# A change to a kernel

A Trainium2 kernel in raw Bass. Each change is traced through the code before it is run; then its result is given, and at the end why.

## The inputs

From the reference program:

~~~python
kernel_name = 'mk_gnn_resnorm_d4_gnn_r8_a2a342'
~~~

The reference program's inputs, by name, type and shape:

~~~text
x: float32 [6250, 256]
src: int32 [100000]
dst: int32 [100000]
edge_attr_64: float32 [100000, 64]
edge_type_8: int32 [100000]
node_type_4: int32 [6250]
L0_gnn_Wk: float32 [4, 256, 256]
L0_gnn_bk: float32 [4, 256]
L0_gnn_Wq: float32 [4, 256, 256]
L0_gnn_bq: float32 [4, 256]
L0_gnn_Wv: float32 [4, 256, 256]
L0_gnn_bv: float32 [4, 256]
L0_gnn_Wa: float32 [4, 256, 256]
L0_gnn_ba: float32 [4, 256]
L0_gnn_rel_att: float32 [8, 8, 32, 32]
L0_gnn_rel_msg: float32 [8, 8, 32, 32]
L0_gnn_rel_pri: float32 [8, 8]
L0_gnn_skip: float32 [4]
L1_gnn_W0: float32 [256, 256]
L1_gnn_a_src0: float32 [4, 64]
L1_gnn_a_dst0: float32 [4, 64]
L1_gnn_b0: float32 [256]
L1_gnn_W1: float32 [256, 256]
L1_gnn_a_src1: float32 [4, 64]
L1_gnn_a_dst1: float32 [4, 64]
L1_gnn_b1: float32 [256]
L2_gnn_W: float32 [320, 256]
L2_gnn_b: float32 [256]
L2_gnn_gamma: float32 [256]
L2_gnn_beta: float32 [256]
L3_gnn_weight: float32 [8, 256, 256]
L3_gnn_gamma: float32 [256]
L3_gnn_beta: float32 [256]
~~~

## The kernel

This version passes the check below. Parts that the changes do not touch are left out, as marked.

~~~python
from contextlib import ExitStack
import concourse.bass as bass
from concourse import mybir
fp32 = mybir.dt.float32
i32 = mybir.dt.int32
bf16 = mybir.dt.bfloat16
ALU = mybir.AluOpType
ACT = mybir.ActivationFunctionType
AX = mybir.AxisListType
P = 128
N, E = 6250, 100000
D = 256
TYPES, RELS, HEADS = 4, 8, 8
DK = D // HEADS
GHEADS = 4
GHID = D // GHEADS
DE = 64
T = -(-N // P)
# ... lines 19 to 21 left out
J = C
S = -(-(C + T) // 8) * 8
CB = -(-C // P)
SH = S // 2
GW = 4
WAYS = 4
HROW = D + 8
BIG = 1e30
ds = bass.ds
# ... lines 31 to 41 left out
def col(ap2, w):
    return ap2.unsqueeze(2).to_broadcast([ap2.shape[0], ap2.shape[1], w])
def grouped(eng, groups, body, last=0, ways=2):
    turns = max(1, (groups - last) // ways)
    for kk in range(min(ways, groups)):
        body(kk, kk, 0)
    if turns > 1:
        with eng.Fori(1, turns) as i:
            for g in range(ways):
                body(i * ways + g, g, i)
    for kk in range(ways * turns, groups):
        body(kk, kk % ways, kk // ways)
def after(k, count):
    return not isinstance(k, int) or k >= count
def before(k, end):
    return not isinstance(k, int) or k < end
# ... lines 58 to 68 left out
def segmented_scan(nc, k, ctx, name, items, step_op, join_op, init):
    Q = len(items)
    sb = lambda n, s: ctx.enter_context(nc.sbuf_tensor(f"{name}_{n}", s, fp32))
    last = sb("last", [P, 2, Q])
# ... lines 73 to 75 left out
    ps = ctx.enter_context(nc.psum_tensor(f"{name}_ps", [P, 512], fp32))
    s_last = (k.semaphore(f"{name}_s_last"))
    s_turned = (k.semaphore(f"{name}_s_turned"))
# ... lines 79 to 118 left out
        sem = lambda n: (k.semaphore(n))
# ... lines 120 to 131 left out
def plan_steps(nc, k):
    with ExitStack() as ctx:
        sb = lambda n, s, d=fp32: ctx.enter_context(nc.sbuf_tensor(n, s, d))
        sem = lambda n: (k.semaphore(n))
# ... lines 136 to 140 left out
        before = sb("p_before", [P, CB, S])
# ... lines 142 to 145 left out
        ps = ctx.enter_context(nc.psum_tensor("p_ps", [P, 2, 512], fp32))
        s_in, s_iota, s_ch, s_before, s_sum, s_z = (sem("p_" + n) for n in
# ... lines 148 to 195 left out
def to_steps(nc, k, name, source, width, picked, integer):
    with ExitStack() as ctx:
        sem = lambda n: (k.semaphore(f"{name}_{n}"))
# ... lines 199 to 201 left out
        if integer:
            rows = ctx.enter_context(nc.sbuf_tensor(name + "_rows", [P, CB, P * width], fp32))
        ps = ctx.enter_context(nc.psum_tensor(name + "_ps", [P, 4, 512], fp32))
        s_zero, s_in, s_rows, s_out, s_kept, s_ch = (sem(n) for n in ("zero", "in", "rows", "out", "kept", "ch"))
# ... lines 206 to 214 left out
        def _(dve):
# ... lines 216 to 220 left out
            for n, (q, out, add) in enumerate(picked):
                dve.wait_ge(s_out, n + 1)
                half = ps[:, 2 * (n % 2):2 * (n % 2) + 2, 0:SH]
# ... lines 224 to 226 left out
        def _(pe):
# ... lines 228 to 231 left out
            for n, (q, _, _) in enumerate(picked):
# ... lines 233 to 241 left out
                ins.then_inc(s_out, 1)
def steps_of_graph(nc, k):
    to_steps(nc, k, "ts_src", k.src.rearrange("(c p) -> c p", p=P), 1, [(0, k.src_step[:], 0.0)], True)
    with ExitStack() as ctx:
# ... lines 246 to 248 left out
        sem = lambda n: (k.semaphore(n))
        s_ch, s_ps = sem("sg_ch"), sem("sg_ps")
        ps = ctx.enter_context(nc.psum_tensor("sg_ps", [P, 2, 512], fp32))
# ... lines 252 to 266 left out
def sort_positions(nc, k):
    with ExitStack() as ctx:
        sb = lambda n, s, d=fp32: ctx.enter_context(nc.sbuf_tensor("so_" + n, s, d))
        sem = lambda n: (k.semaphore("so_" + n))
        vals = sb("vals", [P, 5, J])
        same = sb("same", [P, 2, J])
        hot = sb("hot", [P, RELS + 1, J])
# ... lines 274 to 278 left out
        s_in, s_ch, s_iota, s_out = sem("in"), sem("ch"), sem("iota"), sem("out")
# ... lines 280 to 286 left out
        def _(pool):
            pool.iota(hot[:, RELS, :], [[1, J]], 0, J, allow_small_or_imprecise_dtypes=True).then_inc(s_iota, 1)
# ... lines 289 to 326 left out
def scatter_sorted(nc, k, ctx):
    sb = lambda n, s, d=fp32: ctx.enter_context(nc.sbuf_tensor("sc_" + n, s, d))
    sem = lambda n: (k.semaphore("sc_" + n))
# ... lines 330 to 334 left out
    groups, rest = J // GW, J % GW
# ... lines 336 to 340 left out
    def pool_part():
        pool = nc.gpsimd
        pool.memset(edge[:], -1.0).then_inc(s_edge, 1)
        def write(kk, g, turn, n=GW):
            if after(kk, 2):
                pool.wait_ge(s_wrote[g], turn * (16 * GW))
            pool.tensor_copy(at[:, g, 0:n], k.position[:, ds(kk * GW, n)])
            pool.tensor_copy(row[:, g, 0:n, :], k.rows[:, ds(kk * GW, n), :]).then_inc(s_staged, 1)
# ... lines 349 to 352 left out
                                        row[:, g, q, :], None).then_inc(s_wrote[g], 16)
        grouped(pool, groups, write)
        write(groups, groups % 2, groups // 2, rest)
        turns = [(groups + 1 - g) // 2 for g in range(2)]
        for g in range(2):
            extra = 16 * rest if groups % 2 == g else 0
            pool.wait_ge(s_wrote[g], 16 * GW * turns[g] + extra)
# ... lines 360 to 365 stand in the diff
        sem = lambda n: (k.semaphore("ht_" + n))
        scatter_sp, scatter_pool = scatter_sorted(nc, k, ctx)
        w = sb("w", [P, 2 * TYPES, FQ])
        bias = sb("bias", [TYPES, FQ])
        rel_w = sb("rel_w", [P, 2, 2, RELS, P])
        pri = sb("pri", [P, RELS, HEADS])
        xt = sb("xt", [P, 2, D])
        s_xt = [sem(f"xt{g}") for g in range(2)]
        xm = sb("xm", [P, 2, TYPES, D])
        hot = sb("hot", [P, 2, TYPES])
        xT = sb("xT", [P, 2, 2 * TYPES, P])
        maskT = sb("maskT", [TYPES, 2, P])
        q_out = sb("q_out", [P, 2, D])
        kv = sb("kv", [P, 2, 2 * D])
# ... lines 380 to 389 stand in the diff
        s_qout = [sem(f"qout{g}") for g in range(2)]
        s_relout = [sem(f"relout{g}") for g in range(2)]
        block = ctx.enter_context(nc.Block())
        def rel_piece(g, m):
            kind, half, rh = m // 4, (m // 2) % 2, m % 2
            return rel_out[:, g, kind, 4 * rh:4 * rh + 4, half * P:(half + 1) * P]
        @block.gpsimd
# ... lines 397 to 399 left out
        def _(sp):
            def load(u, g, turn):
                if after(u, 2):
                    sp.wait_ge(s_xm, u - 1)
                sp.dma_start(xt[:, g, :], k.x[ds(u * P, P), :]).then_inc(s_xt[g], 16)
# ... lines 405 to 408 left out
            for n, (wt, bt) in enumerate(((k.L0_Wk, k.L0_bk), (k.L0_Wv, k.L0_bv), (k.L0_Wq, k.L0_bq))):
                sp.dma_start(w[:, :, n * D:(n + 1) * D], wt.rearrange("t (h i) o -> i (t h) o", i=P)).then_inc(s_w, 16)
                sp.dma_start(bias[:, n * D:(n + 1) * D], bt).then_inc(s_w, 16)
            sp.wait_ge(s_zero, 1)
            for m, mat in enumerate((k.L0_rel_att, k.L0_rel_msg)):
                for h in range(HEADS):
                    b = DK * (h % 4)
                    sp.dma_start(rel_w[b:b + DK, m, h // 4, :, b:b + DK],
                                 mat[:, h, :, :].rearrange("r d e -> d r e")).then_inc(s_w, 16)
            sp.dma_start(pri[:], k.L0_rel_pri.partition_broadcast(P)).then_inc(s_w, 16)
            scatter_sp()
            def store(u, g, turn):
                if before(u, T - 2):
                    load(u + 2, g, turn + 1)
                sp.wait_ge(s_q, u + 1)
                sp.dma_start(k.q_table[ds(u * P, P), :], q_out[:, g, :]).then_inc(s_qout[g], 16)
                sp.wait_ge(s_even, u * 4 + 4)
                sp.wait_ge(s_odd, u * 4 + 4)
# ... lines 427 to 434 left out
        def _(dve):
# ... lines 436 to 442 left out
            dve.wait_ge(s_w, 16 * (6 + 2 * HEADS + 1))
# ... lines 444 to 448 left out
            def mask(u, g, turn):
                if after(u, 2):
                    dve.wait_ge(s_turn, u - 1)
                dve.wait_ge(s_xt[g], turn * 16 + 16)
                v.tensor_copy(hot[:, g, :], k.type_mask[:, ds(u, 1), :].squeeze(1))
                for t in range(TYPES):
                    ins = v.tensor_scalar(xm[:, g, t, :], xt[:, g, :],
                                          k.type_mask[:, ds(u, 1), t:t + 1].squeeze(1), None, ALU.mult)
                ins.then_inc(s_xm, 1)
            mask(0, 0, 0)
            def tile(u, g, turn):
                if before(u, T - 1):
                    mask(u + 1, 1 - g, turn + g)
                if before(u, T):
                    dve.wait_ge(s_qkv, u + 1)
                    if after(u, 2):
                        dve.wait_ge(s_kvT, u - 1)
                    v.tensor_copy(kv[:, g, :], p_qkv[:, 0, :]).then_inc(s_kv, 1)
                if after(u, 1):
                    o = 1 - g
                    if after(u, 3):
# ... lines 470 to 476 stand in the diff
            def copy(o, i):
                return nc.scalar.activation(o, i, ACT.Copy)
            def turned(u, g):
# ... lines 480 to 486 stand in the diff
            turned(0, 0)
            def tile(u, g, turn):
                if before(u, T):
                    act.wait_ge(s_qkv, u + 1)
                    if after(u, 2):
                        act.wait_ge(s_qout[g], turn * 16)
                    copy(q_out[:, g, :], p_qkv[:, 1, 0:D]).then_inc(s_q, 1)
                if before(u, T - 1):
                    turned(u + 1, 1 - g)
                if after(u, 1):
                    o = 1 - g
                    if after(u, 3):
# ... lines 499 to 505 stand in the diff
                        act.wait_ge(s_rel, u * 8 - 8)
                    copy(kvT[:, g, :, :], p_kvT[:].rearrange("p (c n) -> p c n", n=P)).then_inc(s_kvTs, 1)
            grouped(act, T + 1, tile, last=2)
        @block.tensor
        def _(pe):
            mm, tr = nc.tensor.matmul, nc.tensor.transpose
            def turn_x(u, g):
# ... lines 513 to 523 stand in the diff
                if before(u, T):
                    pe.wait_ge(s_xT, u + 1)
                    if after(u, 1):
                        pe.wait_ge(s_q, u)
                        pe.wait_ge(s_kv, u)
                    for lo, hi in ((0, 512), (512, FQ)):
                        o = p_qkv[:, lo // 512, 0:hi - lo]
                        for c in range(2 * TYPES):
                            mm(o, xT[:, g, c, :], w[:, c, lo:hi], start=(c == 0), stop=False)
                        ins = mm(o, maskT[:, g, :], bias[:, lo:hi], start=False, stop=True)
                    ins.then_inc(s_qkv, 1)
                if before(u, T - 1):
                    turn_x(u + 1, 1 - g)
                if after(u, 1):
# ... lines 538 to 547 stand in the diff
                    pe.wait_ge(s_kv, u + 1)
                    if after(u, 1):
                        pe.wait_ge(s_kvTs, u)
                    for c in range(4):
                        ins = tr(p_kvT[:, c * P:(c + 1) * P], kv[:, g, c * P:(c + 1) * P], k.ident[:])
                    ins.then_inc(s_kvT, 1)
            grouped(pe, T + 1, tile, last=2)
def place_rows(nc, k):
    blocks = -(-S // P)
    with ExitStack() as ctx:
        sem = lambda n: k.semaphore("pr_" + n)
        turned = ctx.enter_context(nc.sbuf_tensor("pr_turned", [P, blocks, P], fp32))
        ps = ctx.enter_context(nc.psum_tensor("pr_ps", [P, 2, 512], fp32))
        s_turn, s_kept, s_out = sem("turn"), sem("kept"), sem("out")
        block = ctx.enter_context(nc.Block())
        last = S - (blocks - 1) * P
        @block.tensor
        def _(pe):
            for b in range(blocks):
                n = P if b < blocks - 1 else last
                ins = nc.tensor.transpose(ps[0:n, b // 4, (b % 4) * P:(b % 4 + 1) * P], k.place[:, b * P:b * P + n], k.ident[:])
            ins.then_inc(s_turn, 1)
        @block.vector
        def _(dve):
            dve.wait_ge(s_turn, 1)
            nc.vector.tensor_copy(turned[:, 0:4, :], ps[:, 0, :].rearrange("p (b n) -> p b n", n=P))
            nc.vector.tensor_copy(turned[:, 4:blocks - 1, :], ps[:, 1, 0:(blocks - 5) * P].rearrange("p (b n) -> p b n", n=P))
            nc.vector.tensor_copy(turned[0:last, blocks - 1, :], ps[0:last, 1, (blocks - 5) * P:(blocks - 4) * P]).then_inc(s_kept, 1)
        @block.sync
        def _(sp):
            sp.wait_ge(s_kept, 1)
            rows = k.place_row.rearrange("(s p) -> s p", p=P)
            for b in range(blocks):
                n = P if b < blocks - 1 else last
                sp.dma_start(rows[b * P:b * P + n, :], turned[0:n, b, :]).then_inc(s_out, 16)
            sp.wait_ge(s_out, 16 * blocks)
def hgt_scores(nc, k):
    with ExitStack() as ctx:
        sb = lambda n, s, d=fp32: ctx.enter_context(nc.sbuf_tensor("hs_" + n, s, d))
        sem = lambda n: k.semaphore("hs_" + n)
# ... lines 588 to 591 left out
        hot = sb("hot", [P, 2, GW * P])
        product = sb("product", [P, GW, D])
        part = sb("part", [P, 1])
        ps = ctx.enter_context(nc.psum_tensor("hs_ps", [P, 2, GW, D], fp32))
        s_q, s_iota, s_staged, s_go, s_hot, s_query, s_product, s_score = (
# ... lines 597 to 600 left out
        groups = S // GW
        @block.sync
        def _(sp):
            sp.dma_start(q_rows[:], k.q_table.rearrange("(t p) d -> p t d", p=P)).then_inc(s_q, 16)
            def load(kk, g, turn):
                if after(kk, WAYS):
                    sp.wait_ge(s_hot, kk - (WAYS - 1))
                sp.dma_start(place[:, g, :], k.place_row[ds(kk * GW * P, GW * P)].partition_broadcast(P)).then_inc(s_place[g], 16)
            grouped(sp, groups, load, ways=WAYS)
        @block.scalar
        def _(act):
            def stage(kk, g, turn):
                if after(kk, WAYS):
                    act.wait_ge(s_got[g], turn * (16 * GW))
                nc.scalar.activation(at[:, g, :], k.pair_step[:, ds(kk * GW, GW)], ACT.Copy).then_inc(s_staged, 1)
            grouped(act, groups, stage, ways=WAYS)
        @block.gpsimd
        def _(pool):
            pool.iota(part[:], [[0, 1]], 0, 1, allow_small_or_imprecise_dtypes=True).then_inc(s_iota, 1)
            def gather(kk, g, turn):
                pool.wait_ge(s_staged, kk + 1)
                if after(kk, WAYS):
                    pool.wait_ge(s_product, kk - (WAYS - 1))
# ... lines 624 to 629 left out
        def _(pe):
            registers = [nc.tensor.alloc_register(f"hs_window{q}") for q in range(GW)]
            pe.wait_ge(s_q, 16)
            def query(kk, way, turn):
# ... lines 634 to 636 left out
                if after(kk, 2):
                    pe.wait_ge(s_product, kk - 1)
# ... lines 639 to 644 left out
        def _(dve):
            v = nc.vector
            dve.wait_ge(s_iota, 1)
            def compare(kk, way, turn):
# ... lines 649 to 651 left out
                v.tensor_scalar(hot[:, way % 2, :], place[:, way, :], part[:, 0:1], None, ALU.is_equal).then_inc(s_hot, 1)
            compare(0, 0, 0)
            def dot(kk, way, turn):
# ... lines 655 to 660 left out
                v.tensor_tensor(product[:], ps[:, way % 2, :, :], key[:, way, :, :], ALU.mult).then_inc(s_product, 1)
                dve.wait_ge(s_product, kk + 1)
                v.tensor_reduce(k.step_w[:, ds(kk * GW, GW), :], product[:].rearrange("p n (h d) -> p n h d", d=DK),
                                AX.X, ALU.add).then_inc(s_score, 1)
            grouped(dve, groups, dot, last=WAYS, ways=WAYS)
def scores_to_edges(nc, k, score):
    blocks = -(-S // P)
    last = S - (blocks - 1) * P
    H = HEADS
    with ExitStack() as ctx:
        sb = lambda n, s: ctx.enter_context(nc.sbuf_tensor("se_" + n, s, fp32))
        ps = lambda n, s: ctx.enter_context(nc.psum_tensor("se_ps_" + n, s, fp32))
        sem = lambda n: k.semaphore("se_" + n)
# ... lines 674 to 676 left out
        p_turn, p_pick, p_out = ps("turn", [P, 2, 4, P]), ps("pick", [P, 2, P]), ps("out", [P, 2, 2, 512])
        s_turn, s_kept, s_pick, s_pickT, s_out, s_tiles, s_loaded = (
            sem(n) for n in ("turn", "kept", "pick", "pickT_s", "out", "tiles_s", "loaded"))
# ... lines 680 to 747 left out
def hgt_softmax(nc, k, score):
    with ExitStack() as ctx:
        sb = lambda n, s, d=fp32: ctx.enter_context(nc.sbuf_tensor("sm_" + n, s, d))
        sem = lambda n: (k.semaphore("sm_" + n))
# ... lines 752 to 757 left out
        s_in, s_ch, s_shift, s_exp, s_w, s_out = (sem(n) for n in ("in", "ch", "shift", "exp", "w", "out"))
        heads = range(HEADS)
# ... lines 760 to 801 left out
def aggregate(nc, k, name, table, table_row, numbers, width, weights=None, heads=0, extra=0, count=False):
    row = D + extra + count
    with ExitStack() as ctx:
        sb = lambda n, s, d=fp32: ctx.enter_context(nc.sbuf_tensor(f"{name}_{n}", s, d))
        sem = lambda n: (k.semaphore(f"{name}_{n}"))
        at = sb("at", [P, WAYS, GW], i32)
        got = sb("got", [P, WAYS, GW, max(table_row, row)])
        hot = sb("hot", [P, WAYS, GW, P])
# ... lines 810 to 814 left out
        groups = S // GW
# ... lines 816 to 827 left out
        def _(act):
            def stage(kk, g, turn):
                if after(kk, WAYS):
                    act.wait_ge(s_got[g], turn * (16 * GW))
                nc.scalar.activation(at[:, g, :], numbers[:, ds(kk * GW, GW)], ACT.Copy).then_inc(s_staged, 1)
# ... lines 833 to 869 left out
            def add(kk, g):
                windows = four(v, registers, k.step_window, kk, T - 1)
                for q in range(GW):
                    dve.wait_ge(s_summed, kk * GW + (q + 1))
                    if after(kk, 1) or q:
                        dve.wait_ge(s_added, kk * GW + q)
                    o = k.acc[:, ds(windows[q], 1), 0:row].squeeze(1)
                    v.tensor_tensor(o, o, p_sum[:, g, q, 0:row], ALU.add).then_inc(s_added, 1)
# ... lines 878 to 885 left out
def hgt_update(nc, k):
    with ExitStack() as ctx:
        sb = lambda n, s, d=fp32: ctx.enter_context(nc.sbuf_tensor("hu_" + n, s, d))
        ps = lambda n, s: ctx.enter_context(nc.psum_tensor("hu_ps_" + n, s, fp32))
        sem = lambda n: (k.semaphore("hu_" + n))
# ... lines 891 to 894 left out
        rest = sb("rest", [P, T])
        xm = sb("xm", [P, 2, TYPES, D])
        hot = sb("hot", [P, 2, TYPES])
        xT = sb("xT", [P, 2, 2 * TYPES, P])
        maskT = sb("maskT", [TYPES, 2, P])
        p_turn, p_hot, p_out = ps("turn", [P, 2, 2, 512]), ps("hot", [P, 2, 512]), ps("out", [P, 2, 512])
        s_x, s_w, s_ch, s_skip, s_sig = (sem(n) for n in ("x", "w", "ch", "skip", "sig"))
        s_xm, s_turn, s_xT, s_out, s_added = (sem(n) for n in ("xm", "turn", "xT", "out", "added"))
        block = ctx.enter_context(nc.Block())
        @block.sync
        def _(sp):
            sp.dma_start(skip[:], k.L0_skip.partition_broadcast(P)).then_inc(s_skip, 16)
            sp.dma_start(w[:], k.L0_Wa.rearrange("t (h i) o -> i (t h) o", i=P)).then_inc(s_w, 16)
            sp.dma_start(bias[:], k.L0_ba).then_inc(s_w, 16)
            sp.dma_start(k.x_now[:], k.x.rearrange("(t p) d -> p t d", p=P)).then_inc(s_x, 16)
        @block.vector
        def _(dve):
# ... lines 912 to 914 left out
            link(v.tensor_scalar(share[:], k.type_mask[:, :, 0], skip[:, 0:1], None, ALU.mult))
            for t in range(1, TYPES):
                link(v.scalar_tensor_tensor(share[:], k.type_mask[:, :, t], skip[:, t:t + 1], share[:], ALU.mult, ALU.add))
            link(v.tensor_scalar(rest[:], share[:], -1.0, 2.0, ALU.mult, ALU.add))
            dve.wait_ge(s_x, 16)
            link(v.tensor_tensor(k.x_now[:], k.x_now[:], col(rest[:], D), ALU.mult))
            def mask(u, g):
                if after(u, 2):
                    dve.wait_ge(s_turn, u - 1)
                v.tensor_copy(hot[:, g, :], k.type_mask[:, ds(u, 1), :].squeeze(1))
                for t in range(TYPES):
                    ins = v.tensor_scalar(xm[:, g, t, :], k.acc[:, ds(u, 1), 0:D].squeeze(1),
# ... lines 927 to 939 stand in the diff
            nc.scalar.activation(skip[:], skip[:], ACT.Sigmoid).then_inc(s_sig, 1)
            def turned(u, g, turn):
                act.wait_ge(s_turn, u + 1)
                if after(u, 2):
                    act.wait_ge(s_out, u - 1)
                nc.scalar.activation(maskT[:, g, :], p_hot[0:TYPES, g, 0:P], ACT.Copy)
                for h in range(2):
                    ins = nc.scalar.activation(xT[:, g, 4 * h:4 * h + 4, :],
                                               p_turn[:, g, h, :].rearrange("p (c n) -> p c n", n=P), ACT.Copy)
                ins.then_inc(s_xT, 1)
            grouped(act, T, turned)
        @block.tensor
        def _(pe):
            mm, tr = nc.tensor.matmul, nc.tensor.transpose
            def turn_x(u, g):
                pe.wait_ge(s_xm, u + 1)
                if after(u, 2):
                    pe.wait_ge(s_xT, u - 1)
                tr(p_hot[0:TYPES, g, 0:P], hot[:, g, :], k.ident[:])
                for c in range(2 * TYPES):
                    ins = tr(p_turn[:, g, c // 4, (c % 4) * P:(c % 4 + 1) * P],
                             xm[:, g, c // 2, (c % 2) * P:(c % 2 + 1) * P], k.ident[:])
                ins.then_inc(s_turn, 1)
            pe.wait_ge(s_w, 32)
            turn_x(0, 0)
            def tile(u, g, turn):
                if before(u, T - 1):
                    turn_x(u + 1, 1 - g)
                pe.wait_ge(s_xT, u + 1)
                if after(u, 2):
                    pe.wait_ge(s_added, u - 1)
                for c in range(2 * TYPES):
                    mm(p_out[:, g, 0:D], xT[:, g, c, :], w[:, c, :], start=(c == 0), stop=False)
                mm(p_out[:, g, 0:D], maskT[:, g, :], bias[:], start=False, stop=True).then_inc(s_out, 1)
            grouped(pe, T, tile, last=1)
def node_products(nc, k, name, x, weight, cols, table, bias=None, attention=None):
    W = 512
    pieces = -(-cols // W)
    width = min(W, cols)
    extra = 2 * GHEADS if attention else 0
    with ExitStack() as ctx:
        sb = lambda n, s, d=fp32: ctx.enter_context(nc.sbuf_tensor(f"{name}_{n}", s, d))
        ps = lambda n, s: ctx.enter_context(nc.psum_tensor(f"{name}_ps_{n}", s, fp32))
        sem = lambda n: (k.semaphore(f"{name}_{n}"))
        w = sb("w", [P, 2, cols])
        xs = sb("xs", [P, 2, D])
        xT = sb("xT", [P, 2, 2, P])
        out = sb("out", [P, 2, cols + extra])
        b = sb("b", [1, cols]) if bias is not None else None
        if attention:
# ... lines 990 to 997 stand in the diff
        @block.sync
        def _(sp):
            for view, first in weight:
                for h in range(2):
                    sp.dma_start(w[:, h, first:first + view.shape[1]], view[h * P:(h + 1) * P, :]).then_inc(s_w, 16)
            if bias is not None:
                sp.dma_start(b[:], bias.unsqueeze(0)).then_inc(s_w, 16)
            if attention:
                for m, a in enumerate(attention):
                    sp.dma_start(vecs[:, m, :], a.rearrange("h d -> (h d)").partition_broadcast(P)).then_inc(s_w, 16)
            def store(u, g, turn):
                if attention:
                    sp.wait_ge(s_row, u + 1)
                else:
                    sp.wait_ge(s_kept, u * pieces + pieces)
                sp.dma_start(table[ds(u * P, P), :], out[:, g, :]).then_inc(s_stored[g], 16)
            grouped(sp, T, store)
# ... lines 1015 to 1017 left out
        def _(act):
            copy = lambda o, i: nc.scalar.activation(o, i, ACT.Copy)
            def take(u, g):
                if after(u, 2):
                    act.wait_ge(s_turn, u - 1)
                copy(xs[:, g, :], x[:, ds(u, 1), :].squeeze(1)).then_inc(s_xs, 1)
            def turned(u, g):
                act.wait_ge(s_turn, u + 1)
                if after(u, 2):
                    act.wait_ge(s_out, u * pieces - pieces)
                copy(xT[:, g, :, :], p_turn[:, g, 0:2 * P].rearrange("p (c n) -> p c n", n=P)).then_inc(s_xT, 1)
# ... lines 1029 to 1031 left out
            def tile(u, g, turn):
                if before(u, T - 1):
                    turned(u + 1, 1 - g)
                if before(u, T - 2):
# ... lines 1036 to 1038 left out
                for m in range(pieces):
                    bank = m % 2 if pieces > 1 else g
                    act.wait_ge(s_out, u * pieces + (m + 1))
                    copy(out[:, g, m * W:m * W + width], p_out[:, bank, 0:width]).then_inc(s_kept, 1)
            grouped(act, T, tile, last=3)
        @block.vector
        def _(dve):
            if not attention:
                return
            v = nc.vector
            dve.wait_ge(s_w, 16 * loads)
            def tile(u, g, turn):
                dve.wait_ge(s_kept, u + 1)
                if after(u, 1):
                    dve.wait_ge(s_row, u)
# ... lines 1054 to 1061 stand in the diff
            def turn_x(u, g):
                pe.wait_ge(s_xs, u + 1)
                if after(u, 2):
                    pe.wait_ge(s_xT, u - 1)
                for c in range(2):
                    ins = nc.tensor.transpose(p_turn[:, g, c * P:(c + 1) * P], xs[:, g, c * P:(c + 1) * P], k.ident[:])
                ins.then_inc(s_turn, 1)
            pe.wait_ge(s_w, 16 * loads)
            turn_x(0, 0)
            def tile(u, g, turn):
                if before(u, T - 1):
                    turn_x(u + 1, 1 - g)
                pe.wait_ge(s_xT, u + 1)
                for m in range(pieces):
                    bank = m % 2 if pieces > 1 else g
                    if after(u, 1) or m >= 2:
                        if pieces > 1 or after(u, 2):
                            pe.wait_ge(s_kept, u * pieces + (m - 1))
# ... lines 1080 to 1085 left out
                    ins.then_inc(s_out, 1)
            grouped(pe, T, tile, last=1)
def norm_rows(nc, k, name, x, eps, other=None, scale=None, store=None):
    CH = 7
    chunks = T // CH
    with ExitStack() as ctx:
        sb = lambda n, s, d=fp32: ctx.enter_context(nc.sbuf_tensor(f"{name}_{n}", s, d))
        sem = lambda n: (k.semaphore(f"{name}_{n}"))
# ... lines 1094 to 1100 left out
            both = sb("both", [P, 2, D])
# ... lines 1102 to 1126 left out
        def _(dve):
# ... lines 1128 to 1130 left out
            def variance(c):
                dve.wait_ge(s_square, c + 1)
                v.tensor_reduce(var[:, c * CH:(c + 1) * CH], square[:, c % 2, :, :], AX.X, ALU.add).then_inc(s_var, 1)
            for c in range(chunks):
# ... lines 1135 to 1139 left out
                v.tensor_tensor(x[:, t, :], x[:, t, :], col(total[:, t], D), ALU.subtract).then_inc(s_centred, 1)
# ... lines 1141 to 1157 left out
def segment_starts(nc, k):
    with ExitStack() as ctx:
        sb = lambda n, s, d=fp32: ctx.enter_context(nc.sbuf_tensor("st_" + n, s, d))
        sem = lambda n: (k.semaphore("st_" + n))
# ... lines 1162 to 1169 left out
        ps = ctx.enter_context(nc.psum_tensor("st_ps", [P, 512], fp32))
# ... lines 1171 to 1205 left out
def source_parts(nc, k):
    with ExitStack() as ctx:
        sb = lambda n, s, d=fp32: ctx.enter_context(nc.sbuf_tensor("sr_" + n, s, d))
        sem = lambda n: k.semaphore("sr_" + n)
        ints = sb("ints", [P, 2, J], i32)
        vals = sb("vals", [P, 2, J])
        s_in, s_ch, s_out, s_done = sem("in"), sem("ch"), sem("out"), sem("done")
# ... lines 1213 to 1215 left out
        def _(sp):
            sp.dma_start(ints[:, 0, :], flat(k.src_by_column)).then_inc(s_in, 16)
            sp.dma_start(ints[:, 1, :], flat(k.src)).then_inc(s_in, 16)
            sp.wait_ge(s_out, 1)
# ... lines 1220 to 1223 left out
        def _(dve):
# ... lines 1225 to 1227 left out
            link(v.tensor_scalar(ints[:, 0, :], ints[:, 0, :], P - 1, None, ALU.bitwise_and))
            link(v.tensor_scalar(ints[:, 1, :], ints[:, 1, :], 7, None, ALU.arith_shift_right))
            v.tensor_copy(vals[:], ints[:]).then_inc(s_out, 1)
def gat_lookup(nc, k, name, es):
    H, W = GHEADS, T * GHEADS
    with ExitStack() as ctx:
        sb = lambda n, s, d=fp32: ctx.enter_context(nc.sbuf_tensor(f"{name}_{n}", s, d))
# ... lines 1235 to 1242 stand in the diff
        whole = sb("whole", [P, W])
        high = sb("high", [P, J])
        to = sb("to", [P, 1], i32)
        node = sb("node", [P, 8])
        ps = ctx.enter_context(nc.psum_tensor(f"{name}_ps", [P, 2, 2, 512], fp32))
        s_high, s_iota, s_ch, s_parts, s_hot, s_rows, s_product, s_es, s_go, s_node = (
            sem(n) for n in ("s_high", "s_iota", "s_ch", "s_parts", "s_hot", "s_rows", "s_product", "s_es", "s_go", "s_node"))
        s_pick = sem("s_pick")
# ... lines 1251 to 1253 left out
        groups, rest = J // GW, J % GW
        @block.sync
        def _(sp):
            sp.dma_start(high[:], k.src_high.rearrange("(p j) -> p j", j=J)).then_inc(s_high, 16)
            def load(kk, g, turn, n=GW):
                if after(kk, WAYS):
                    sp.wait_ge(s_hot, kk - (WAYS - 1))
                sp.dma_start(low[:, g, 0:n * P], k.src_low[ds(kk * GW * P, n * P)].partition_broadcast(P)).then_inc(s_low[g], 16)
            grouped(sp, groups, load, ways=WAYS)
            load(groups, groups % WAYS, groups // WAYS, rest)
        @block.gpsimd
        def _(pool):
            pool.iota(part[:], [[0, 1]], 0, 1, allow_small_or_imprecise_dtypes=True).then_inc(s_iota, 1)
            pool.wait_ge(s_iota, 1)
            def put(u):
# ... lines 1269 to 1271 left out
                pool.tensor_copy(node[:], k.node8[:, ds(u, 1), :].squeeze(1)).then_inc(s_node, 1)
# ... lines 1273 to 1276 left out
            def compare(kk, way, turn, n=GW):
# ... lines 1278 to 1282 left out
                pool.tensor_scalar(hot[:, g, 0:n * P], low[:, way, 0:n * P], part[:, 0:1], None, ALU.is_equal).then_inc(s_hot, 1)
# ... lines 1284 to 1290 left out
        def _(pe):
            pe.wait_ge(s_parts, 1)
            def rows(kk, way, turn, n=GW):
                g = way % 2
                pe.wait_ge(s_hot, kk + 1)
                if after(kk, 2):
                    pe.wait_ge(s_product, kk - 1)
                for q in range(n):
                    for m in range(3):
                        ins = nc.tensor.matmul(ps[:, g, q // 2, (q % 2) * W:(q % 2 + 1) * W], hot[:, g, q * P:(q + 1) * P],
                                               parts[:, m, :], start=(m == 0), stop=(m == 2))
                ins.then_inc(s_rows, 1)
            grouped(pe, groups, rows, ways=WAYS)
            rows(groups, groups % WAYS, groups // WAYS, rest)
        @block.vector
        def _(dve):
            v = nc.vector
            link = chained(dve, s_ch)
            link(v.tensor_copy(whole[:].rearrange("p (t h) -> p t h", h=H), k.node8[:, :, 0:H]))
            link(v.tensor_copy(left[:], whole[:]))
            for m in range(3):
# ... lines 1312 to 1336 stand in the diff
        sb = lambda n, s, d=fp32: ctx.enter_context(nc.sbuf_tensor(f"{name}_{n}", s, d))
        sem = lambda n: (k.semaphore(f"{name}_{n}"))
        flat = k.acc[:].rearrange("p t w -> p (t w)")
        cut = lambda lo, w: flat[:, lo * J:(lo + w) * J].rearrange("p (j w) -> p j w", w=w)
        out, fwd, bwd = cut(0, 8), cut(8, H), cut(12, H)
        ints = k.step_w[:].rearrange("p s h -> p (s h)")[:, 0:3 * J].rearrange("p (q j) -> p q j", j=J).bitcast(i32)
        node = k.step_w[:].rearrange("p s h -> p (s h)")[:, 0:8 * J].rearrange("p (j w) -> p j w", w=8)
        tmp = sb("tmp", [P, J, H])
        same = sb("same", [P, 2, J])
        gate = tmp[:].rearrange("p j h -> p (j h)")[:, 0:2 * J].rearrange("p (w j) -> p w j", j=J)
        s_in, s_ch, s_shift, s_exp, s_w, s_out = (sem(n) for n in ("s_in", "s_ch", "s_shift", "s_exp", "s_w", "s_out"))
        spread = segmented_scan(nc, k, ctx, name + "_n", [(node[:, :, q], out[:, :, q], same[:, 0, :], False) for q in range(8)],
                                ALU.mult, ALU.add, 0.0)
        tops = [segmented_scan(nc, k, ctx, f"{name}_m{way}", [(o[:, :, h], es[:, :, h], gate[:, way, :], way == 1) for h in range(H)],
# ... lines 1351 to 1353 left out
        def _(sp):
# ... lines 1355 to 1357 left out
            sp.wait_ge(s_w, 1)
            sp.dma_start(k.weight_dram.rearrange("(p j) h -> p j h", j=J), out).then_inc(s_out, 16)
            sp.wait_ge(s_out, 16)
# ... lines 1361 to 1370 left out
        def _(dve):
# ... lines 1372 to 1390 left out
            v.tensor_tensor(out[:, :, H:2 * H], fwd, bwd, ALU.subtract).then_inc(s_shift, 1)
            link(v.tensor_scalar(same[:, 1, :], same[:, 1, :], -1.0, 1.0, ALU.mult, ALU.add))
            dve.wait_ge(s_exp, 1)
            v.tensor_tensor(out[:, :, H:2 * H], out[:, :, H:2 * H], col(same[:, 1, :], H), ALU.mult).then_inc(s_w, 1)
def gat_update(nc, k, name, bias, residual):
    H = GHEADS
    CH = 7
    chunks = T // CH
    with ExitStack() as ctx:
        sb = lambda n, s, d=fp32: ctx.enter_context(nc.sbuf_tensor(f"{name}_{n}", s, d))
        sem = lambda n: (k.semaphore(f"{name}_{n}"))
# ... lines 1402 to 1406 left out
        s_row = [sem(f"s_row{g}") for g in range(2)]
        block = ctx.enter_context(nc.Block())
        @block.sync
        def _(sp):
            sp.dma_start(b[:], bias.partition_broadcast(P)).then_inc(s_b, 16)
            rows = k.h_table.rearrange("(t p) w -> p t w", p=P)
            for c in range(chunks):
                if c >= 2:
                    sp.wait_ge(s_done, c - 1)
                sp.dma_start(row[:, c % 2, :, :], rows[:, c * CH:(c + 1) * CH, 0:D]).then_inc(s_row[c % 2], 16)
        @block.vector
        def _(dve):
# ... lines 1419 to 1425 left out
            heads = lambda a: a.rearrange("p t (h d) -> p (t h) d", d=GHID)
            per = lambda a, t: col(a[:, t, :].rearrange("p t h -> p (t h)"), GHID)
            for c in range(chunks):
                t = slice(c * CH, (c + 1) * CH)
                dve.wait_ge(s_row[c % 2], (c // 2) * 16 + 16)
# ... lines 1431 to 1439 left out
def mlp_aggregate(nc, k):
    with ExitStack() as ctx:
        sb = lambda n, s, d=fp32: ctx.enter_context(nc.sbuf_tensor("ml_" + n, s, d))
        ps = lambda n, s: ctx.enter_context(nc.psum_tensor("ml_ps_" + n, s, fp32))
        sem = lambda n: (k.semaphore("ml_" + n))
# ... lines 1445 to 1451 left out
        hot = sb("hot", [P, WAYS, GW, P])
        p_turn = ps("turn", [P, 512])
        p_edge = ps("edge", [P, GW, D])
        p_sum = ps("sum", [P, 2, GW, D])
        s_w, s_staged, s_go, s_turn, s_turned, s_edge, s_pre, s_hot, s_message, s_summed, s_added, s_zero = (
            sem(n) for n in ("s_w", "staged", "go", "turn_s", "turned", "edge_s", "pre", "hot_s", "message_s", "summed", "added", "zero"))
# ... lines 1458 to 1460 left out
        groups = S // GW
# ... lines 1462 to 1560 left out
            def add(kk, g):
                windows = four(v, registers, k.step_window, kk, T - 1)
                for q in range(GW):
                    dve.wait_ge(s_summed, kk * GW + (q // 2 * 2 + 2))
                    if after(kk, 1) or q:
                        dve.wait_ge(s_added, kk * GW + q)
                    o = k.acc[:, ds(windows[q], 1), 0:D].squeeze(1)
                    v.tensor_tensor(o, o, p_sum[:, g, q, :], ALU.add).then_inc(s_added, 1)
# ... lines 1569 to 1576 left out
def norm_columns(nc, k):
# ... lines 1578 to 1580 left out
    with ExitStack() as ctx:
        sb = lambda n, s, d=fp32: ctx.enter_context(nc.sbuf_tensor("bn_" + n, s, d))
        sem = lambda n: (k.semaphore("bn_" + n))
        square = sb("square", [P, 2, CH, D])
        both = sb("both", [P, 2, D])
# ... lines 1586 to 1588 left out
        ps = ctx.enter_context(nc.psum_tensor("bn_ps", [P, 2, 512], fp32))
        s_scale, s_ch, s_sum, s_var, s_centred, s_square, s_squares, s_root, s_eps = (
# ... lines 1591 to 1599 left out
            def add(o, view, t):
                rows = N - full * P if t == full else P
                return nc.tensor.matmul(o, k.ones[0:rows, :], view[0:rows, :], start=(t == 0), stop=(t == T - 1))
# ... lines 1603 to 1640 left out
def build(nc, a, out, upto=99):
    k = Shared(nc)
    with ExitStack() as ctx:
        sb = lambda n, s, d=fp32: ctx.enter_context(nc.sbuf_tensor(n, s, d))
# ... lines 1645 to 1682 left out
        k.ident = sb("ident", [P, P])
        k.ones = sb("ones", [P, P])
        k.window_iota = sb("window_iota", [P, GW, P])
        k.pick = sb("pick", [P, CB, S])
# ... lines 1687 to 1721 left out
        k.node8 = sb("node8", [P, T, 8])
# ... lines 1723 to 1735 left out
        for n, (x, w, a_src, a_dst, bias) in enumerate(((k.x_now[:], k.L1_W0, k.L1_a_src0, k.L1_a_dst0, k.L1_b0),
                                                         (acc, k.L1_W1, k.L1_a_src1, k.L1_a_dst1, k.L1_b1))):
            node_products(nc, k, f"gp{n}", x, [(w, 0)], D, k.h_table, attention=(a_src, a_dst))
            with ExitStack() as scan:
                es = scan.enter_context(nc.sbuf_tensor(f"es{n}", [P, J, GHEADS], fp32))[:]
# ... lines 1741 to 1790 left out
~~~

## The check

Each version is built for the chip and then run in the instruction-level simulator with its race detector on. The run must end, and the outputs must be finite and agree with the reference within bounds. A version can fail by a data race, a semaphore race, a deadlock, NaN or inf, wrong values, a read of memory that it has not written, or a refusal by the build. The simulator fills memory that was never written with NaN and refuses most reads of bytes that still belong to an earlier tile.

## Change 1, to the kernel above

~~~diff
--- before.py
+++ after.py
@@ -360,6 +360,7 @@
     return sp_part, pool_part
 def hgt_tables(nc, k):
     FQ = 3 * D
+    BANKS = 3
     with ExitStack() as ctx:
         sb = lambda n, s, d=fp32: ctx.enter_context(nc.sbuf_tensor("ht_" + n, s, d))
         ps = lambda n, s: ctx.enter_context(nc.psum_tensor("ht_" + n, s, fp32))
@@ -380,10 +381,10 @@
         kvT = sb("kvT", [P, 2, 4, P])
         rel_out = sb("rel_out", [P, 2, 2, RELS, D])
         p_turn = ps("p_turn", [P, 2, 512])
-        p_hot = ps("p_hot", [P, 512])
         p_qkv = ps("p_qkv", [P, 2, 512])
+        p_hot = p_qkv[0:TYPES, 1, D:D + P]
         p_kvT = ps("p_kvT", [P, 512])
-        p_rel = ps("p_rel", [P, 2, 512])
+        p_rel = ps("p_rel", [P, BANKS, 512])
         s_x, s_zero, s_w, s_ch = (sem(n) for n in ("x", "zero", "w", "ch"))
         s_xm, s_turn, s_xT, s_qkv, s_q, s_kv, s_kvT, s_kvTs, s_rel, s_even, s_odd = (
             sem(n) for n in ("xm", "turn", "xT", "qkv", "q", "kv", "kvT", "kvTs", "rel", "even", "odd"))
@@ -470,7 +471,7 @@
                         dve.wait_ge(s_relout[o], (turn if g == 1 else turn - 1) * 32)
                     for m in range(0, 8, 2):
                         dve.wait_ge(s_rel, u * 8 + (m - 7))
-                        v.tensor_copy(rel_piece(o, m), p_rel[:, m % 2, :].rearrange("p (r e) -> p r e", e=P)).then_inc(s_even, 1)
+                        v.tensor_copy(rel_piece(o, m), p_rel[:, m % BANKS, :].rearrange("p (r e) -> p r e", e=P)).then_inc(s_even, 1)
             grouped(dve, T + 1, tile, last=2)
         @block.scalar
         def _(act):
@@ -480,7 +481,7 @@
                 act.wait_ge(s_turn, u + 1)
                 if after(u, 2):
                     act.wait_ge(s_qkv, u - 1)
-                copy(maskT[:, g, :], p_hot[0:TYPES, 0:P])
+                copy(maskT[:, g, :], p_hot)
                 for h in range(2):
                     ins = copy(xT[:, g, 4 * h:4 * h + 4, :], p_turn[:, h, :].rearrange("p (c n) -> p c n", n=P))
                 ins.then_inc(s_xT, 1)
@@ -499,7 +500,7 @@
                         act.wait_ge(s_relout[o], (turn if g == 1 else turn - 1) * 32)
                     for m in range(1, 8, 2):
                         act.wait_ge(s_rel, u * 8 + (m - 7))
-                        copy(rel_piece(o, m), p_rel[:, m % 2, :].rearrange("p (r e) -> p r e", e=P)).then_inc(s_odd, 1)
+                        copy(rel_piece(o, m), p_rel[:, m % BANKS, :].rearrange("p (r e) -> p r e", e=P)).then_inc(s_odd, 1)
                 if before(u, T):
                     act.wait_ge(s_kvT, u + 1)
                     if after(u, 2):
@@ -513,11 +514,12 @@
                 pe.wait_ge(s_xm, u + 1)
                 if after(u, 1):
                     pe.wait_ge(s_xT, u)
-                tr(p_hot[0:TYPES, 0:P], hot[:, g, :], k.ident[:])
                 for c in range(2 * TYPES):
-                    ins = tr(p_turn[:, c // 4, (c % 4) * P:(c % 4 + 1) * P],
-                             xm[:, g, c // 2, (c % 2) * P:(c % 2 + 1) * P], k.ident[:])
-                ins.then_inc(s_turn, 1)
+                    tr(p_turn[:, c // 4, (c % 4) * P:(c % 4 + 1) * P],
+                       xm[:, g, c // 2, (c % 2) * P:(c % 2 + 1) * P], k.ident[:])
+                if after(u, 1):
+                    pe.wait_ge(s_q, u)
+                tr(p_hot, hot[:, g, :], k.ident[:]).then_inc(s_turn, 1)
             pe.wait_ge(s_w, 16 * (6 + 2 * HEADS + 1))
             turn_x(0, 0)
             def tile(u, g, turn):
@@ -538,10 +540,14 @@
                     o = 1 - g
                     pe.wait_ge(s_kvTs, u)
                     for m in range(8):
-                        if after(u, 2) or m >= 2:
-                            pe.wait_ge(s_odd if m % 2 else s_even, u * 4 + (m // 2 - 4))
+                        if m >= BANKS:
+                            j = m - BANKS
+                            pe.wait_ge(s_odd if j % 2 else s_even, u * 4 + (j // 2 - 3))
+                        elif after(u, 2):
+                            j = max(i for i in range(8) if i % BANKS == m)
+                            pe.wait_ge(s_odd if j % 2 else s_even, u * 4 + (j // 2 - 7))
                         kind, half, rh = m // 4, (m // 2) % 2, m % 2
-                        mm(p_rel[:, m % 2, :], kvT[:, o, 2 * kind + half, :],
+                        mm(p_rel[:, m % BANKS, :], kvT[:, o, 2 * kind + half, :],
                            rel_w[:, kind, half, 4 * rh:4 * rh + 4, :].rearrange("p r e -> p (r e)"),
                            start=True, stop=True).then_inc(s_rel, 1)
                 if before(u, T):
@@ -927,13 +933,14 @@
                                           k.type_mask[:, ds(u, 1), t:t + 1].squeeze(1), None, ALU.mult)
                 ins.then_inc(s_xm, 1)
             mask(0, 0)
+            mask(1, 1)
             def tile(u, g, turn):
-                if before(u, T - 1):
-                    mask(u + 1, 1 - g)
+                if before(u, T - 2):
+                    mask(u + 2, g)
                 dve.wait_ge(s_out, u + 1)
                 o = k.x_now[:, ds(u, 1), :].squeeze(1)
                 v.scalar_tensor_tensor(o, p_out[:, g, 0:D], share[:, ds(u, 1)], o, ALU.mult, ALU.add).then_inc(s_added, 1)
-            grouped(dve, T, tile, last=1)
+            grouped(dve, T, tile, last=3)
         @block.scalar
         def _(act):
             act.wait_ge(s_skip, 16)
@@ -990,8 +997,8 @@
             vecs = sb("vecs", [P, 2, D])
             product = sb("product", [P, 2, D])
         p_turn, p_out = ps("turn", [P, 2, 512]), ps("out_ps", [P, 2, 512])
-        s_w, s_xs, s_turn, s_xT, s_out, s_kept, s_prod, s_row = (
-            sem(n) for n in ("s_w", "s_xs", "s_turn", "s_xT", "s_out", "s_kept", "s_prod", "s_row"))
+        s_w, s_xs, s_turn, s_xT, s_out, s_kept, s_prod, s_sum, s_row = (
+            sem(n) for n in ("s_w", "s_xs", "s_turn", "s_xT", "s_out", "s_kept", "s_prod", "s_sum", "s_row"))
         s_stored = [sem(f"s_stored{g}") for g in range(2)]
         loads = len(weight) * 2 + (bias is not None) + (2 if attention else 0)
         block = ctx.enter_context(nc.Block())
@@ -1054,8 +1061,9 @@
                 v.tensor_tensor(product[:], out[:, g, 0:D].unsqueeze(1).to_broadcast([P, 2, D]), vecs[:], ALU.mult).then_inc(s_prod, 1)
                 dve.wait_ge(s_prod, u + 1)
                 heads = product[:].rearrange("p a (h d) -> p (a h) d", d=GHID)
-                v.tensor_reduce(k.node8[:, ds(u, 1), :].squeeze(1), heads, AX.X, ALU.add)
-                v.tensor_reduce(out[:, g, D:D + extra], heads, AX.X, ALU.add).then_inc(s_row, 1)
+                v.tensor_reduce(k.node8[:, ds(u, 1), :].squeeze(1), heads, AX.X, ALU.add).then_inc(s_sum, 1)
+                dve.wait_ge(s_sum, u + 1)
+                v.tensor_scalar(out[:, g, D:D + extra], k.node8[:, ds(u, 1), :].squeeze(1), 1.0, None, ALU.mult).then_inc(s_row, 1)
             grouped(dve, T, tile)
         @block.tensor
         def _(pe):
@@ -1235,8 +1243,8 @@
         sem = lambda n: (k.semaphore(f"{name}_{n}"))
         low = sb("low", [P, WAYS, GW * P])
         hot = sb("hot", [P, 2, GW * P], bf16)
-        pick = sb("pick", [P, GW, T])
-        product = sb("product", [P, GW, W])
+        pick = sb("pick", [P, 2, GW, T])
+        product = sb("product", [P, 2, GW, W])
         part = sb("part", [P, 1])
         parts = sb("parts", [P, 3, W], bf16)
         left = sb("left", [P, W])
@@ -1312,25 +1320,36 @@
                 link(v.tensor_copy(parts[:, m, :], left[:]))
                 link(v.tensor_tensor(left[:], left[:], parts[:, m, :], ALU.subtract))
             v.tensor_copy(whole[:], left[:]).then_inc(s_parts, 1)
-            def choose(kk, way, turn, n=GW):
-                g = way % 2
-                if after(kk, 1):
-                    dve.wait_ge(s_es, kk)
-                v.tensor_tensor(pick[:, 0:n, :], k.window_iota[:, 0:n, 0:T], col(high[:, ds(kk * GW, n)], T), ALU.is_equal).then_inc(s_pick, 1)
+            dve.wait_ge(s_high, 16)
+            def pick_window(kk, g, n=GW):
+                if after(kk, 2):
+                    dve.wait_ge(s_product, kk - 1)
+                v.tensor_tensor(pick[:, g, 0:n, :], k.window_iota[:, 0:n, 0:T], col(high[:, ds(kk * GW, n)], T), ALU.is_equal).then_inc(s_pick, 1)
+            def multiply(kk, g, n=GW):
+                if after(kk, 2):
+                    dve.wait_ge(s_es, kk - 1)
                 dve.wait_ge(s_pick, kk + 1)
                 dve.wait_ge(s_rows, kk + 1)
                 for b in range(-(-n // 2)):
                     c = min(2, n - 2 * b)
-                    ins = v.tensor_tensor(product[:, 2 * b:2 * b + c, :].rearrange("p q (t h) -> p (q t) h", h=H),
+                    ins = v.tensor_tensor(product[:, g, 2 * b:2 * b + c, :].rearrange("p q (t h) -> p (q t) h", h=H),
                                           ps[:, g, b, 0:c * W].rearrange("p (a h) -> p a h", h=H),
-                                          col(pick[:, 2 * b:2 * b + c, :].rearrange("p q t -> p (q t)"), H), ALU.mult)
+                                          col(pick[:, g, 2 * b:2 * b + c, :].rearrange("p q t -> p (q t)"), H), ALU.mult)
                 ins.then_inc(s_product, 1)
+            def add(kk, g, n=GW):
                 dve.wait_ge(s_product, kk + 1)
-                v.tensor_reduce(es[:, ds(kk * GW, n), :], product[:, 0:n, :].rearrange("p q (t h) -> p q h t", h=H),
+                v.tensor_reduce(es[:, ds(kk * GW, n), :], product[:, g, 0:n, :].rearrange("p q (t h) -> p q h t", h=H),
                                 AX.X, ALU.add).then_inc(s_es, 1)
-            dve.wait_ge(s_high, 16)
-            grouped(dve, groups, choose, ways=WAYS)
-            choose(groups, groups % WAYS, groups // WAYS, rest)
+            pick_window(0, 0)
+            def choose(kk, way, turn):
+                multiply(kk, way % 2)
+                if before(kk, groups - 1):
+                    pick_window(kk + 1, 1 - way % 2)
+                add(kk, way % 2)
+            grouped(dve, groups, choose, last=WAYS + 1, ways=WAYS)
+            pick_window(groups, groups % 2, rest)
+            multiply(groups, groups % 2, rest)
+            add(groups, groups % 2, rest)
 def gat_softmax(nc, k, name, es):
     H = GHEADS
     with ExitStack() as ctx:
~~~

### Trace

1. Hunks in order.
- `hgt_tables` storage: `p_hot` becomes `p_qkv[0:TYPES, 1, D:D + P]`, and `p_rel` grows from 2 to 3 banks.
- Vector and Scalar readers of `p_rel` use `m % BANKS`; Scalar reads `p_hot` whole.
- Tensor `turn_x`: the hot transpose moves last, gains a wait on `s_q`, and carries `s_turn`.
- Tensor rel loop: new waits on `s_even` and `s_odd`.
- `hgt_update`: `mask` runs two tiles ahead, `last=3`.
- `node_products`: new `s_sum`; the second reduce becomes a `tensor_scalar` from `node8`.
- `gat_lookup`: `pick` and `product` get two slots; `choose` splits into `pick_window`, `multiply` and `add`, with `last=WAYS + 1`.

2. PSUM space in `hgt_tables`. Before: 2+1+2+1+2 = 8 banks. After: `p_turn` 2, `p_qkv` 2, `p_kvT` 1, `p_rel` 3 = 8. This equals the eight banks. The old version filled all eight too, so no unseen tensor needs one.

3. `p_hot` aliasing. FQ = 768, so the second qkv piece writes bank 1 columns 0:256, and `p_hot` holds columns 256:384 on partitions 0-3. The bytes are disjoint, but the bank is shared. Does a transpose hit bank 1 while Scalar reads q? In `tile(u)`, `turn_x(u + 1)` runs `pe.wait_ge(s_q, u + 1)` before the transpose, and Scalar's q copy of tile u raises `s_q` to u+1. For `turn_x(0)` no q read exists. Does it hit while Scalar still reads the old mask? `turn_x(u + 1)` has waited `s_xT` at u+1, given by the last copy of `turned(u)`, which follows the mask copy in Scalar's FIFO. Vector reads only `p_qkv[:, 0, :]`. Both readers are closed.

4. Does the qkv matmul of tile u collide with Scalar's read of `p_hot`? `pe.wait_ge(s_xT, u + 1)` stands before it. Written bits: the PSUM page of the Trainium skill says a first matmul clears bits over a whole bank for the quadrants it writes, not data. The transpose of u+1 comes after the qkv group of u has stopped and q was read. The next group opens with `start=(c == 0)` after the mask has been read. No open group loses its bits.

5. `s_turn` now rides on the hot transpose, last in order. The TensorE page states matmuls complete in program order, so `p_turn` is complete as well. The output [4, 128] from input [128, 4] with the identity has the same shape as before.

6. Can the earlier `s_q` wait deadlock? Tensor in `tile(u)` has issued qkv of u. Scalar's q copy of u needs its own `tile(u-1)` finished: rel of u-2 and the kvT copy of u-1, both fed in Tensor `tile(u-1)`. It also needs `s_qout[g]` from store u-2. That store follows store u-3, whose `s_even` and `s_odd` waits are met by pieces of tile u-3 made in Tensor `tile(u-2)`. Everything lies behind Tensor's position. Then `turned(u+1)` waits for `s_turn` u+2, which follows the q copy. No cycle.

7. Rel banks. m = 0..7 uses banks 0,1,2,0,1,2,0,1. For m >= 3 the prior user is j = m-3 of the same tile u-1; its count is 4(u-1)+j//2+1 = 4u+j//2-3, the written value. For m=3: `s_even` >= 4u-3, piece 0, read by Vector. For m=4: `s_odd` >= 4u-3, piece 1. For m=7: j=4, `s_even` >= 4u-1, piece 4, correct. For m < 3 and u >= 2 the last users are j = 6, 7, 5 of tile u-2, with count 4u+j//2-7: `s_even` 4u-4, `s_odd` 4u-4, `s_odd` 4u-5. At u=2 these are 4, 4, 3, and piece 5 is the third odd one. At u=1 the banks are fresh. Readers wait for `s_rel` 8u+m-7, which is 8(u-1)+m+1. Since each new write into a bank follows its previous reader, Vector and Scalar never share one. Vector reaches even pieces after `kv` of u, and Scalar reaches odd ones after `turned(u+1)`; both inputs were issued before the rel loop. At u=49 only rel remains.

8. `hgt_update`. `mask(u + 2, g)` waits `s_turn` >= u+1, meaning `turn_x(u)` has consumed slot g; u+2 has the parity of u. `turn_x(u)` runs in Tensor `tile(u-1)` with `s_xm` >= u+1 from an earlier mask and `s_xT` >= u-1. For u=0: `turn_x(0)` needs `mask(0, 0)` only. Tensor then needs `s_xm` 2 from `mask(1, 1)`, already issued. No cycle.

9. Loop bounds: (49-3)//2 = 23 turns, so the loop covers kk 2..45 and the tail is 46, 47, 48. `before(46, 47)` gives `mask(48, 0)`; 47 and 48 add none. Masks 0..48 occur once, in order. `k.acc`, which mask reads, is not written by this tile body.

10. `node_products`. The first reduce fills `node8` slot u with 2·4 = 8 values and raises `s_sum`; Vector waits u+1, then copies [P, 8] times 1.0 into `out[:, g, D:D + 8]`. Fp32 in and out gives the same values. The next `product` write waits `s_row` >= u, whose instruction ran after the reduce finished. Store still waits `s_row`. Slot reuse of `out` rests on `s_kept` and Scalar's left-out lines, as the access timing of those bytes is unchanged. How many semaphores `k.semaphore` keeps is left out; one more name per call is a residual risk.

11. `gat_lookup` space: `pick` grows 784 bytes and `product` 3136, 3920 in all. The total cannot be formed from the printed lines, since the persistent tensors are partly left out.

12. `gat_lookup` slots. Taking C = 782 from E, `groups` = 195 and `rest` = 2. Start: `pick_window(0, 0)`. kk=0: multiply slot 0 waits `s_pick` 1 and `s_rows` 1; pick 1 into slot 1; add waits `s_product` 1. kk=1: multiply slot 1, then `pick_window(2, 0)` waits `s_product` 1, so slot 0's reader has completed. kk=2: multiply waits `s_es` 1, so `add(0)` has read product slot 0. Middle kk=100: multiply waits `s_es` 99, pick 101 waits `s_product` 100. The `s_pick`, `s_product` and `s_es` counts are all earlier on Vector, so none of these waits looks forward.

13. Loop edge: (195-5)//4 = 47; loop kk 4..187, tail 188..194. At 194 `before(194, 194)` is false, so pick 195 is made once, afterwards, in slot 1 with n=2. Its `multiply` has b=0, c=2: output [P, 98, 4] from 392 PSUM columns and a `pick` of 98. The `(q t)` merge holds, as q steps 196 = 49·4. Tensor's `s_product` kk-1 wait still means multiply kk-2, and the ways parity is kept by WAYS = 4. `dve.wait_ge(s_high, 16)` now precedes the first pick. Totals of `s_pick`, `s_product` and `s_es` stay one per group.

14. Weighing. No fault was found in the printed lines. The riskiest access is the hot transpose into bank 1 of `p_qkv`, closed by `pe.wait_ge(s_q, u)` in `turn_x` together with `pe.wait_ge(s_xT, u)`. What remains is SBUF room in `gat_lookup` and the semaphore supply, both unseen. The forecast is a pass.

Verdict before the run: it passes the check (chance of passing: 88 in 100).

### Result

The version passed the check.

## Why change 1 passed

A near version failed with a data race:

~~~text
PsumBankConflict: PSUM bank conflict (core 0): Activation READ(ht_p_qkv) and the earlier PE WRITE(ht_p_qkv) both use PSUM bank 3, partitions 0-31, and nothing orders them: the earlier instruction is PE instruction #80 and engine Activation is only synchronized with PE instructions through #79.
Prior Instruction I-1303 :  PE Matmult wait:S[ht_xT]>=1 out=[dt.float32@ht_p_qkv_set+768:[[1024, 4], [1, 128]]] in=[dt.float32@ident_set:[[128, 128], [1, 128]], dt.float32@ht_hot_set+4:[[8, 128], [1, 4]]] start_tensor_calc=True stop_tensor_calc=True is_transpose=True tile_size=(128, 32) tile_position=(0, 0) 
[cut]
~~~

From that version to this one:

~~~diff
--- before.py
+++ after.py
@@ -515,9 +515,10 @@
                 if after(u, 1):
                     pe.wait_ge(s_xT, u)
-                tr(p_hot, hot[:, g, :], k.ident[:])
                 for c in range(2 * TYPES):
-                    ins = tr(p_turn[:, c // 4, (c % 4) * P:(c % 4 + 1) * P],
-                             xm[:, g, c // 2, (c % 2) * P:(c % 2 + 1) * P], k.ident[:])
-                ins.then_inc(s_turn, 1)
+                    tr(p_turn[:, c // 4, (c % 4) * P:(c % 4 + 1) * P],
+                       xm[:, g, c // 2, (c % 2) * P:(c % 2 + 1) * P], k.ident[:])
+                if after(u, 1):
+                    pe.wait_ge(s_q, u)
+                tr(p_hot, hot[:, g, :], k.ident[:]).then_inc(s_turn, 1)
             pe.wait_ge(s_w, 16 * (6 + 2 * HEADS + 1))
             turn_x(0, 0)
@@ -1063,5 +1064,5 @@
                 v.tensor_reduce(k.node8[:, ds(u, 1), :].squeeze(1), heads, AX.X, ALU.add).then_inc(s_sum, 1)
                 dve.wait_ge(s_sum, u + 1)
-                v.tensor_copy(out[:, g, D:D + extra], k.node8[:, ds(u, 1), :].squeeze(1)).then_inc(s_row, 1)
+                v.tensor_scalar(out[:, g, D:D + extra], k.node8[:, ds(u, 1), :].squeeze(1), 1.0, None, ALU.mult).then_inc(s_row, 1)
             grouped(dve, T, tile)
         @block.tensor
~~~

`p_hot` now lies in bank 1 of `p_qkv`, columns 256 to 383, beside the q columns 0 to 255 that Scalar copies out. The bytes are disjoint, but the rule is by bank and quadrant. The PSUM page says two engines must not access one bank and quadrant at once, and the message enforces this.

Inside `turn_x(u)`, `pe.wait_ge(s_q, u)` orders the transpose after Scalar's q copy of tile u-1. `pe.wait_ge(s_xT, u)` orders it after the previous mask copy.

The near version issued `tr(p_hot, ...)` first, behind the `s_xT` wait but with no `s_q` wait in `turn_x`. Its message shows PE #80 with `wait:S[ht_xT]>=1`, so this is `turn_x(1)`. The write starts at element 768 = 512 + 256, in bank 3: two banks of `p_turn`, then the second of `p_qkv`. Scalar is synchronized only through #79. The message does not print the reader, but the code leaves only the q copy of tile 0, which waits `s_qkv` >= 1. The mask copy of `turned(0)` is ordered before #80 by the `s_xT` wait, and the later reads wait for Tensor instructions after #80.

The differing lines in `turn_x` move the transpose last, put the `s_q` wait before it and hang `s_turn` on it. The other differing line, in `node_products`, does not touch `p_qkv`. In the kernel before the change, `p_hot` had its own bank, so no such wait was needed. On the chip the PSUM page describes this overlap as a collision error with bad reads; that was not run.

The trace in hindsight. The forecast was right. Step 3 decided it: it tested the shared bank rather than the disjoint bytes and closed both readers with `s_q` and `s_xT`.

The recount agrees on 8 banks, the rel counts 4, 4, 3 at u=2, loops 2..45 and 4..187, and 784 + 3136 = 3920 bytes.

Step 12 took C = 782 from E, since its line is left out; step 10 rested on left-out Scalar lines for reuse of `out`, and steps 10 and 11 left semaphore supply and SBUF room open. The pass settles both of these for this build.

To carry over. When a PSUM tile is moved into a bank that another tile uses, check each access, read or write, against every other engine's reads and writes of that bank and quadrant, even where the columns are disjoint, and find what orders each pair.
